# A change to a kernel

A Trainium2 kernel in raw Bass. Each change is traced through the code before it is run; then its result is given, and at the end why.

## The inputs

From the reference program:

~~~python
kernel_name = 'mk_flamingo_gated_d1_seqx_r8_3ce19a'
~~~

The reference program's inputs, by name, type and shape:

~~~text
x: float32 [64, 64, 128]
ctx_1024: float32 [64, 64, 128]
mask_Bx1xS2_if1: int32 [64, 1, 64]
g_xattn: float32 [1]
g_ffn: float32 [1]
L0_xattn_Wq: float32 [128, 128]
L0_xattn_bq: float32 [128]
L0_xattn_Wk: float32 [128, 128]
L0_xattn_bk: float32 [128]
L0_xattn_Wv: float32 [128, 128]
L0_xattn_bv: float32 [128]
L0_xattn_Wo: float32 [128, 128]
L0_xattn_bo: float32 [128]
L0_ffn_W1: float32 [8, 128, 512]
L0_ffn_b1: float32 [8, 512]
L0_ffn_W2: float32 [8, 512, 128]
L0_ffn_b2: float32 [8, 128]
L0_ffn_Wr: float32 [128, 8]
L0_ffn_br: float32 [8]
~~~

## The kernel

This version passes the check below. Parts that the changes do not touch are left out, as marked.

~~~python
import math
from contextlib import ExitStack
import numpy as np
import concourse.bass as bass
from concourse import mybir
F32 = mybir.dt.float32
F16 = mybir.dt.float16
I32 = mybir.dt.int32
ALU = mybir.AluOpType
ACT = mybir.ActivationFunctionType
AX = mybir.AxisListType
PE_ENGINE, SP_ENGINE = mybir.EngineType.PE, mybir.EngineType.SP
P = 128
B, S, D = 64, 64, 128
H, HD = 16, 8
T = B * S // P
NE, FF = 8, 512
FC = FF // P
NS = T + NE - 1
NA = 4
STK = 32
ROW_MASK = 25
MASKED = -60000.0
SCALE = 1.0 / math.sqrt(HD)
EPS = 1e-5
OUT_OF_RANGE = 8192
RING = 4
GOT = 20
W_SCALE = 64.0
QX = D + NE
ROW = 144
R_LOGIT, R_MEAN, R_VAR, R_STD, R_GATE, R_ID = 128, 136, 137, 138, 139, 140
CAP = 33 * P
SORTED = NE * CAP + P
GRP = 4
CHUNKS = ((0, 4), (4, 8), (8, 16), (16, 24), (24, 32))
GROUPS = ((0, 6), (6, 13), (13, 20), (20, 27), (27, 32))
EARLY = 2
SPLIT = GROUPS[EARLY][1]
N1 = math.ceil((SPLIT * P - NE * (P - 1)) / P)
N2 = NS - N1
PACK = 8
W1N, W2N = math.ceil(N1 / PACK), math.ceil(N2 / PACK)
F0 = SPLIT + 14
STEPS = F0 + NS + 3
FRING = 20
C_ID, C_COS, C_SIN, C_IOTA, C_REV, C_POW, C_EPS, C_OCT, NCF = 0, 128, 136, 144, 184, 192, 193, 194, 202
K_ID, K_TRI, K_ONE, K_EXP, K_SEL, K_BASE, NCH = 0, 128, 256, 384, 1408, 2432, 2440
def constants():
    f = np.zeros((P, NCF), np.float32)
    h = np.zeros((P, NCH), np.float16)
    r = np.arange(P)
    f[:, C_ID:C_ID + P] = np.eye(P)
    half = HD // 2
    div = np.exp(np.arange(half, dtype=np.float32) * np.float32(-(math.log(10000.0) / half)))
    ang = (np.arange(S, dtype=np.float32)[:, None] * div[None, :]).astype(np.float32)
    cos, sin = np.cos(ang.astype(np.float64)), np.sin(ang.astype(np.float64))
    c = np.repeat(cos, 2, axis=1)
    s = np.stack([-sin, sin], axis=-1).reshape(S, HD)
    f[:, C_COS:C_COS + HD] = np.tile(c, (P // S, 1))
    f[:, C_SIN:C_SIN + HD] = np.tile(s, (P // S, 1))
    f[:, C_IOTA:C_IOTA + NS] = np.arange(NS)[None, :]
    f[:, C_REV:C_REV + NE] = NE - np.arange(NE)[None, :]
    f[:, C_POW] = -0.5
    f[:, C_EPS] = EPS
    f[:, C_OCT:C_OCT + PACK] = 8.0 ** np.arange(PACK)[None, :]
    h[:, K_ID:K_ID + P] = np.eye(P)
    h[:, K_TRI:K_TRI + P] = r[:, None] < r[None, :]
    h[:, K_ONE:K_ONE + P] = 1
    e = h[:, K_EXP:K_EXP + NE * P].reshape(P, NE, P)
    for i in range(NE):
        e[i, i, :] = 1
        e[32 + i, i, :] = 1
    sel = h[:, K_SEL:K_SEL + 8 * P].reshape(P, 8, P)
    for j in range(8):
        for hh in range(2):
            sel[2 * j + hh, j, S * hh:S * hh + S] = -1
    h[:, K_BASE:K_BASE + NE] = (CAP // P) * np.arange(NE)[None, :]
    ids = (P * np.arange(T)[None, :] + r[:, None]).astype(np.int32)
    return f, h, ids
def wait(eng, sem, n):
    if n > 0:
        eng.wait_ge(sem, n)
def alone(eng, passed):
    eng.sem_inc(passed, 1)
def build(nc, x, ctx_t, mask, g_x, g_f, Wq, bq, Wk, bk, Wv, bv, Wo, bo, W1, W1r, W2, b2, Wr, br,
          x_t, WoN, const_f, const_h, const_i, rows, out):
    stack = ExitStack()
    with stack:
        def sb(name, shape, dt=F32):
            return stack.enter_context(nc.sbuf_tensor(name, shape, dt))
        def sem(name):
            return stack.enter_context(nc.semaphore(name))
        cf = sb("cf", [P, NCF])
        ch = sb("ch", [P, NCH], F16)
        ids = sb("ids", [P, T], I32)
        ident = cf[:, C_ID:C_ID + P]
        cos_t = cf[:, C_COS:C_COS + HD]
        sin_t = cf[:, C_SIN:C_SIN + HD]
        ident_h = ch[:, K_ID:K_ID + P]
        tri_h = ch[:, K_TRI:K_TRI + P]
        ones_h = ch[:, K_ONE:K_ONE + P]
        exp_h = ch[:, K_EXP:K_EXP + NE * P].rearrange("p (e n) -> p e n", e=NE)
        sel_h = ch[:, K_SEL:K_SEL + 8 * P].rearrange("p (j n) -> p j n", j=8)
        base_h = ch[:, K_BASE:K_BASE + NE]
        pick = exp_h[:, 0, :]
        avg = sb("avg", [P, P])
        wq_t = sb("wq_t", [P, D])
        wk_t = sb("wk_t", [P, D])
        wr_n = sb("wr_n", [P, NE])
        wqx = sb("wqx", [P, QX])
        wkv = sb("wkv", [P, 2 * D])
        id_wr = sb("id_wr", [P, QX])
        wo_t = sb("wo_t", [P, D])
        wo_n = sb("wo_n", [P, D])
        wo_x = sb("wo_x", [P, QX])
        bq_bc = sb("bq_bc", [P, D])
        bk_f = sb("bk_f", [P, D])
        bk_h = sb("bk_h", [P, D], F16)
        bv_bc = sb("bv_bc", [P, D])
        bo_col = sb("bo_col", [P, 1])
        c_tmp = sb("c_tmp", [P, D])
        c_col = sb("c_col", [P, 3])
        c_bc = sb("c_bc", [P, D])
        c_h = sb("c_h", [P, QX], F16)
        gates = sb("gates", [P, 2])
        tg = sb("tg", [P, 2])
        warm = sb("warm", [P, 3, 2])
        mask_i = sb("mask_i", [P, T], I32)
        mask_f = sb("mask_f", [P, T])
        mask_s = sb("mask_s", [P, T])
        mask_b = sb("mask_b", [P, T])
        br_bc = sb("br_bc", [P, NE])
        w1_f = sb("w1_f", [P, 2, FF])
        w1_h = sb("w1_h", [P, NE, FF], F16)
        w1_l = sb("w1_l", [P, NE, FF], F16)
        w2_f = sb("w2_f", [P, NE, FC, D])
        w1_r = sb("w1_r", [P, 2, FF])
        b2_f = sb("b2_f", [P, D])
        b2_h = sb("b2_h", [P, D], F16)
        x_all = sb("x_all", [P, T, ROW])
        x_int = x_all[:, :, :].bitcast(I32)
        xt_all = sb("xt_all", [P, T, P])
        ct_all = sb("ct_all", [P, T, P])
        st6 = sb("st6", [P, 2, 6])
        mv = sb("mv", [P, T, 2])
        rvar = sb("rvar", [P, T, 1])
        rstd = sb("rstd", [P, T, 1])
        qk = sb("qk", [P, 2, 2 * D])
        rot = sb("rot", [P, 2, 2 * D])
        rot_s = sb("rot_s", [P, 2, 2 * D])
        WIN = 2 * H * STK + 8
        stk = sb("stk", [P, 2, WIN], F16)
        kT = sb("kT", [P, 2, NA, P], F16)
        qT = sb("qT", [P, RING, NA, P], F16)
        kbd = sb("kbd", [P, RING, 2, 2 * NA, 2, S], F16)
        vx = sb("vx", [P, RING, 2, 8, 32])
        mx = sb("mx", [P, 2, P], F16)
        mxT = sb("mxT", [P, 2, P], F16)
        pr = sb("pr", [P, 2, 8, 2, S])
        rden = sb("rden", [P, 2, H])
        on = sb("on", [P, 2, D])
        onT = sb("onT", [P, 2, P])
        st6b = sb("st6b", [P, 2, 6])
        rvar2 = sb("rvar2", [P, T, 1])
        logit = sb("logit", [P, T, NE])
        lmax = sb("lmax", [P, T])
        ldif = sb("ldif", [P, T, NE])
        lexp = sb("lexp", [P, T, NE])
        lsum = sb("lsum", [P, T])
        gate = sb("gate", [P, T])
        eq = sb("eq", [P, T, NE])
        cand = sb("cand", [P, T, NE])
        cmax = sb("cmax", [P, T])
        oh = sb("oh", [P, T + len(GROUPS) + 1, NE], F16)
        place = sb("place", [P, T, NE])
        dest_i = sb("dest_i", [P, T], I32)
        end_i = sb("end_i", [P, NE], I32)
        end_f = sb("end_f", [P, 2, NE])
        n_f = sb("n_f", [P, NE])
        n_i = sb("n_i", [P, 2, 2, NE], I32)
        full = sb("full", [P, 2, NE])
        base = sb("base", [P, 2, 2, 4 + NE])
        started = sb("started", [P, NE + 1])
        done = sb("done", [P, NE])
        room = sb("room", [P, NE - 1])
        jump = sb("jump", [P, 2, NE - 1])
        te_c = sb("te_c", [1, (W1N + W2N) * PACK, NE - 1])
        te_q = sb("te_q", [1, W1N + W2N, PACK, NE - 1])
        off_c = sb("off_c", [1, NS, NE - 1])
        te_w = sb("te_w", [1, W1N + W2N], I32)
        first = sb("first", [1, NS])
        off_f = sb("off_f", [1, 2, NS])
        off_i = sb("off_i", [1, NS], I32)
        blank = sb("blank", [P, ROW])
        blank_i = blank[:, :].bitcast(I32)
        got = sb("got", [P, GOT, ROW])
        got_i = got[:, :, :].bitcast(I32)
        z = sb("z", [P, 2, D])
        gT = sb("gT", [P, 2, 2, P], F16)
        hT = sb("hT", [P, 2, FC, P])
        fin = sb("fin", [P, FRING, D])
        ps = [stack.enter_context(nc.psum_tensor(f"ps{i}", [P, 1024], F32)) for i in range(4)]
        bank = [ps[i // 2][:, 512 * (i % 2):512 * (i % 2) + 512] for i in range(8)]
        ps_st = ps[0]
        ps_s = ps[1]
        ps_onT = bank[4][:, 0:P]
        ps_op = bank[4][:, P:P + QX]
        ps_rank = bank[4][:, 272:272 + 8 * NE]
        ps_end = bank[4][:, 344:344 + NE]
        ps_stk = bank[5].bitcast(F16)
        ps_mx = bank[5].bitcast(F16)[:, 0:P]
        ps_q = bank[6][:, 0:D]
        ps_lx = bank[6][:, D:QX]
        ps_qx = bank[6][:, 0:QX]
        ps_kv = bank[6][:, 2 * D:4 * D]
        ps_o = bank[7][:, 0:2 * P]
        s_wq, s_wkv, s_wr, s_const, s_cf, s_mk, s_qb, s_kb, s_vo, s_late, s_bld, s_ids = (sem(n) for n in (
            "wq_loaded", "wkv_loaded", "wr_loaded", "const16_loaded", "const32_loaded", "mask_loaded", "query_bias_loaded",
            "key_bias_loaded", "output_weights_loaded", "late_weights_loaded", "expert_biases_loaded", "ids_loaded"))
        s_x = [sem(f"x_loaded{c}") for c in range(len(CHUNKS))]
        s_xt = [sem(f"columns_loaded{c}") for c in range(len(CHUNKS))]
        s_w1ld = [sem(f"w1_loaded{i}") for i in range(2)]
        s_w2ld, s_w1c, s_w1hi, s_w1lo = (sem(n) for n in ("w2_loaded", "w1_last_row_taken_off", "w1_hi_made", "w1_lo_made"))
        (s_avg, s_kz, s_z0, s_z1, s_bq, s_mn, s_mb, s_means, s_wc, s_ks, s_tg, s_prep, s_c, s_cs, s_bh, s_idc,
         s_blank, s_oh0, s_wow) = (sem(n) for n in (
             "averager_made", "kbd_zeroed", "biases_zeroed", "stacks_zeroed", "key_bias_split", "mask_steps", "mask_made",
             "means_made", "weights_centred", "key_weights_scaled", "gates_ready", "setup_steps",
             "output_bias_made", "output_bias_split", "expert_biases_split", "ids_copied", "blank_rows_made",
             "count_base_ready", "output_router_scaled"))
        s_vz, s_v1, s_kz2, s_cz = sem("value_buffers_zeroed"), sem("value_ones_made"), sem("kbd_second_half_zeroed"), sem("output_bias_zeroed")
        s_wox, s_const2, s_idw, s_zb = sem("output_router_made"), sem("selectors_loaded"), sem("identity_copied"), sem("expert_biases_zeroed")
        kbd_ld = [sem(f"kbd_loaded{i}") for i in range(RING)]
        (bn_s, bn_a, rv1, rs1, qkv_done, qe_ev, lx_ev, k_ev, v_ev, rope1, rope2, rope_done, hi_done, lo_done, mrow,
         stk_done, kT_ev, qT_ev, s_done, mx_done, mxT_done, mxT_ev, st_done, p_rdy, pv_done, rden_done,
         on_done, onT_done, onT_ev, op_done, x2_done, bn2_s, bn2_a) = (sem(n) for n in (
             "stats", "mean_var", "var_eps", "rstd_made", "projected", "q_scaled", "router_part_copied", "k_copied", "v_copied",
             "rope_cos", "rope_sin", "rope_made", "hi_made", "lo_made", "mask_row_made", "stacks_transposed",
             "kT_copied", "qT_copied", "scores_made", "max_made", "max_transposed", "max_copied", "scoresT_made",
             "probs_made", "pv_made", "rden_made", "o_normalised", "on_transposed", "on_copied",
             "attn_projected", "x2_made", "stats2", "mean_var2"))
        (g_var, g_std, g_step, g_dif, g_exp, g_oh, g_sum, g_rank, g_dest, g_gate, g_end, g_endi, g_off, g_te, g_read) = (
            sem(n) for n in (
                "route_var_eps", "route_rstd", "route_step", "route_differences", "route_exp", "route_onehot",
                "route_counted", "route_ranks", "route_places", "route_gates", "route_ends", "route_ends_copied",
                "tile_offsets", "tile_experts", "route_ranks_read"))
        r_logit, r_first, r_dest = (sem(n) for n in ("route_logit_steps", "route_first_steps", "route_place_steps"))
        g_sent = [sem("early_rows_scattered"), sem("late_rows_scattered")]
        g_fill = sem("blank_rows_stored")
        sp_passed, pool_passed, act_passed = sem("sp_passed"), sem("pool_passed"), sem("act_passed")
        f_z, f_T, f_hi, f_lo, f_h, f_gelu, f_y, f_fin = (sem(n) for n in (
            "ffn_normalised", "ffn_transposed", "ffn_hi", "ffn_lo", "ffn_hidden", "ffn_gelu", "ffn_y", "ffn_final"))
        f_got = [sem(f"ffn_pair_loaded{i}") for i in range(GOT // 2)]
        f_st = [sem(f"ffn_pair_scattered{i}") for i in range(FRING // 2)]
        ct_d = ctx_t.rearrange("d (t n) -> d t n", n=P)
        xt_d = x_t.rearrange("d (t n) -> d t n", n=P)
        x_d = x.rearrange("b s d -> (b s) d").rearrange("(t p) d -> p t d", p=P)
        out_d = out.rearrange("b s d -> (b s) d")
        vec = lambda a: a.rearrange("(o n) -> o n", o=1)
        def chunk_of(t):
            return next(c for c, (a, b) in enumerate(CHUNKS) if a <= t < b)
        def heads(a, first, n):
            return a[:, first:first + n * STK].rearrange("p (h r) -> p h r", r=STK)
        def q_stack(par):
            return heads(stk[:, par, :], 0, H)
        def k_stack(par):
            return heads(stk[:, par, :], H * STK + 8, H)
        def over_h(a, n):
            return a.rearrange("p (o d) -> p o d", o=1).broadcast_to([P, n, HD])
        def pipeline(step):
            for i in range(STEPS):
                step(i)
        def live(t):
            return 0 <= t < T
        def tile(u):
            return 0 <= u < NS
        def t_bank(u):
            return 6 if u < 3 else 6 + u % 2
        def y_bank(u):
            return (5, 0, 1)[u % 3]
        def pair(u):
            return (u + N1 % 2) // 2
        def pair_count(u, ring):
            return 16 * sum(1 for v in range(NS) if pair(v) % ring == pair(u) % ring and pair(v) <= pair(u))
        def out_step(u):
            return min(max(max(SCATTER_AT) + 1 + u // 2, F0 + 4 + u), STEPS - 1)
        def used(which, u):
            return max((v + 1 for v in range(u) if which(v) == which(u)), default=0)
        def sum_at(g):
            return (GROUPS[g][0] if g < len(GROUPS) else T) + g
        def oh_at(g):
            return slice(sum_at(g) + 1, sum_at(g + 1))
        GROUP_AT = {b - 1 + 6: g for g, (a, b) in enumerate(GROUPS)}
        STATS_AT = {i: (4 + 2 * i, 5 + 2 * i) if i < 4 else (i + 8,) for i in range(T - 8)}
        RSTD_AT = {1: 1, 3: 2, 7: 3, 11: 4, 15: 5, 19: 6, 23: 7}
        SCATTER_AT = {**{i: 1 for i in (*range(15, 21), *range(22, 32))}, 32: 4, 36: 3, 37: 4, 41: 3, 42: 2}
        DRAIN_AT = (46, 58, 70)
        EXPERT_AT = {4 + 3 * e: e for e in range(NE)}
        block = stack.enter_context(nc.Block())
        @block.sync
        def _(sp):
            sp.dma_start(wq_t[:, :], Wq).then_inc(s_wq, 16)
            sp.dma_start(wr_n[:, :], Wr).then_inc(s_wr, 16)
            a, b = CHUNKS[0]
            sp.dma_start(x_all[:, a:b, 0:D], x_d[:, a:b, :]).then_inc(s_x[0], 16)
            sp.dma_start(wk_t[:, :], Wk).then_inc(s_wkv, 16)
            sp.dma_start(mask_i[:, :], mask).then_inc(s_mk, 16)
            sp.wait_ge(s_z0, 1)
            for r in (0, 32):
                sp.dma_start(bk_f[r:r + 1, :], vec(bk)).then_inc(s_kb, 16)
            sp.dma_start(bq_bc[:, :], vec(bq).partition_broadcast(P)).then_inc(s_qb, 16)
            sp.dma_start(ch[:, K_EXP + P:], const_h[:, K_EXP + P:]).then_inc(s_const2, 16)
            a, b = CHUNKS[1]
            sp.dma_start(x_all[:, a:b, 0:D], x_d[:, a:b, :]).then_inc(s_x[1], 16)
            sp.dma_start(wo_t[:, :], Wo).then_inc(s_vo, 16)
            sp.dma_start(wo_n[:, :], WoN).then_inc(s_vo, 16)
            sp.dma_start(bv_bc[:, :], vec(bv).partition_broadcast(P)).then_inc(s_vo, 16)
            sp.dma_start(bo_col[:, :], bo.rearrange("(p o) -> p o", o=1)).then_inc(s_vo, 16)
            sp.dma_start(gates[:, 0:1], vec(g_x).partition_broadcast(P)).then_inc(s_late, 16)
            sp.dma_start(gates[:, 1:2], vec(g_f).partition_broadcast(P)).then_inc(s_late, 16)
            sp.dma_start(br_bc[:, :], vec(br).partition_broadcast(P)).then_inc(s_late, 16)
            a, b = CHUNKS[2]
            sp.dma_start(x_all[:, a:b, 0:D], x_d[:, a:b, :]).then_inc(s_x[2], 16)
            def rows_of(c):
                a, b = CHUNKS[c]
                sp.dma_start(x_all[:, a:b, 0:D], x_d[:, a:b, :]).then_inc(s_x[c], 16)
            def columns_of(c):
                a, b = CHUNKS[c]
                sp.dma_start(xt_all[:, a:b, :], xt_d[:, a:b, :]).then_inc(s_xt[c], 16)
            def context_of(c):
                a, b = CHUNKS[c]
                sp.dma_start(ct_all[:, a:b, :], ct_d[:, a:b, :]).then_inc(s_xt[c], 16)
            def step(i):
                t = i - 1
                if live(t):
                    s, par = t % RING, t % 2
                    sp.wait_ge(kT_ev, t + 1)
                    alone(sp, sp_passed)
                    if t < RING:
                        sp.wait_ge(s_kz if t < 2 else s_kz2, 1)
                        alone(sp, sp_passed)
                    wait(sp, st_done, t - RING + 1)
                    alone(sp, sp_passed)
                    for g in range(4):
                        r = slice(STK * g, STK * g + STK)
                        sp.dma_start(kbd[r, s, g // 2, :, g % 2, :],
                                     kT[r, par, :, :].rearrange("p a (b k) -> p (a b) k", b=2)).then_inc(kbd_ld[s], 16)
                if i in (3, 9, 15):
                    columns_of(2 + (i - 3) // 6)
                if i in (5, 11, 17):
                    context_of(2 + (i - 5) // 6)
                if i in (6, 12):
                    rows_of(3 + (i - 6) // 6)
                if i == 2:
                    sp.dma_start(ids[:, :], const_i).then_inc(s_ids, 16)
                if i == 14:
                    sp.wait_ge(s_zb, 1)
                    alone(sp, sp_passed)
                    for r in (0, 32):
                        sp.dma_start(b2_f[r:r + NE, :], b2).then_inc(s_bld, 16)
                if i in EXPERT_AT:
                    e = EXPERT_AT[i]
                    wait(sp, s_w1lo, e - 1)
                    alone(sp, sp_passed)
                    sp.dma_start(w1_f[:, e % 2, :], W1[e, :, :]).then_inc(s_w1ld[e % 2], 16)
                    sp.dma_start(w1_r[:, e % 2, :], W1r[e, :, :]).then_inc(s_w1ld[e % 2], 16)
                    sp.dma_start(w2_f[:, e, :, :], W2[e, :, :].rearrange("(c p) d -> p c d", p=P)).then_inc(s_w2ld, 16)
            pipeline(step)
            def row_tile(t, slot, offset):
                wait(sp, f_fin, t - GOT + 1)
                alone(sp, sp_passed)
                if t >= GOT:
                    u = t - GOT
                    sp.wait_ge(f_st[pair(u) % (FRING // 2)], pair_count(u, FRING // 2))
                    alone(sp, sp_passed)
                sp.dma_start(got[:, slot, :], rows[bass.ds(offset, P), :]).then_inc(f_got[pair(t) % (GOT // 2)], 16)
            def offsets(t, b):
                return nc.values_load_multi_w_load_instructions(
                    off_i[0:1, t:min(t + 8, b)], engines=[SP_ENGINE], min_val=0, max_val=SORTED - P,
                    skip_runtime_bounds_check_because="a tile starts in the region of its expert or on the last blank rows")[1]
            def row_tiles(a, b, offs):
                for t in range(a, b):
                    if t > a and (t - a) % 8 == 0:
                        offs = offsets(t, b)
                    row_tile(t, t % GOT, offs[(t - a) % 8])
            sp.wait_ge(g_off, 1)
            alone(sp, sp_passed)
            offs = offsets(0, N1)
            sp.wait_ge(g_sent[0], 16 * SPLIT)
            alone(sp, sp_passed)
            row_tiles(0, N1, offs)
            sp.wait_ge(s_blank, 2)
            sp.wait_ge(g_endi, 1)
            alone(sp, sp_passed)
            ends = nc.values_load_multi_w_load_instructions(
                end_i[0:1, 0:NE], engines=[SP_ENGINE], min_val=0, max_val=SORTED - P,
                skip_runtime_bounds_check_because="an expert's region starts at CAP * e and takes at most T * P rows")[1]
            for e in range(NE):
                sp.dma_start(rows[bass.ds(ends[e], P), :], blank[:, :]).then_inc(g_fill, 16)
            sp.wait_ge(g_off, 2)
            alone(sp, sp_passed)
            offs = offsets(N1, NS)
            sp.wait_ge(g_sent[1], 16 * (T - SPLIT))
            alone(sp, sp_passed)
            sp.wait_ge(g_fill, 16 * NE)
            alone(sp, sp_passed)
            row_tiles(N1, NS, offs)
        @block.gpsimd
        def _(pool):
            pool.memset(avg[:, :], 1.0 / P).then_inc(s_avg, 1)
            pool.memset(vx[:, :, :, :, :], 0.0).then_inc(s_vz, 1)
            pool.memset(kbd[:, 0:2, :, :, :, :], 0.0).then_inc(s_kz, 1)
            pool.wait_ge(s_cf, 16)
            def rstd_of(c):
                ts = slice(c * GRP, (c + 1) * GRP)
                pool.wait_ge(rv1, c + 1)
                pool.tensor_tensor(rstd[:, ts, :], rvar[:, ts, :],
                                   cf[:, C_POW:C_POW + 1].rearrange("p (o n) -> p o n", o=1).broadcast_to([P, GRP, 1]),
                                   ALU.pow).then_inc(rs1, 1)
            def rstd2_of(g):
                a, b = GROUPS[g]
                pool.wait_ge(g_var, g + 1)
                pool.tensor_tensor(x_all[:, a:b, R_STD:R_STD + 1], rvar2[:, a:b, :],
                                   cf[:, C_POW:C_POW + 1].rearrange("p (o n) -> p o n", o=1).broadcast_to([P, b - a, 1]),
                                   ALU.pow).then_inc(g_std, 1)
            rstd_of(0)
            sent = [0]
            def scatter():
                t = sent[0]
                g = next(n for n, (a, b) in enumerate(GROUPS) if a <= t < b)
                pool.wait_ge(g_dest, g + 1)
                pool.wait_ge(g_gate, g + 1)
                alone(pool, pool_passed)
                pool.indirect_dma_start(
                    out=rows, out_offset=bass.IndirectOffsetOnAxis(ap=dest_i[:, t:t + 1], axis=0),
                    in_=x_all[:, t, :], in_offset=None,
                    bounds_check=SORTED - 1, oob_is_err=False).then_inc(g_sent[t >= SPLIT], 16)
                sent[0] += 1
            def step(i):
                t = i - 1
                if live(t):
                    par = t % 2
                    pool.wait_ge(hi_done, 2 * t + 2)
                    wait(pool, stk_done, t - 1)
                    f = rot[:, par, :].rearrange("p (h d) -> p h d", d=HD)
                    win = heads(stk[:, par, :], 0, 2 * H)
                    pool.tensor_tensor(win[:, :, 16:24], f, win[:, :, 8:16], ALU.subtract).then_inc(lo_done, 1)
                if i >= T and i in GROUP_AT:
                    rstd2_of(GROUP_AT[i])
                for _ in range(SCATTER_AT.get(i, 0)):
                    scatter()
                t = i
                if live(t):
                    par = t % 2
                    pool.wait_ge(qe_ev, t + 1)
                    pool.wait_ge(k_ev, t + 1)
                    wait(pool, hi_done, 2 * t - 2)
                    wait(pool, lo_done, t - 1)
                    f = qk[:, par, :].rearrange("p (h d) -> p h d", d=HD)
                    swapped = qk[:, par, :].rearrange("p (c two) -> p c two", two=2)[:, :, ::-1]
                    sin_p = sin_t.rearrange("p (o c two) -> p o c two", o=1, two=2).broadcast_to([P, 2 * H, HD // 2, 2])
                    pool.tensor_tensor(rot[:, par, :].rearrange("p (h d) -> p h d", d=HD), f, over_h(cos_t, 2 * H),
                                       ALU.mult).then_inc(rope1, 1)
                    pool.tensor_tensor(rot_s[:, par, :].rearrange("p (h c two) -> p h c two", c=HD // 2, two=2),
                                       qk[:, par, :].rearrange("p (h c two) -> p h c two", c=HD // 2, two=2)[:, :, :, ::-1],
                                       sin_p, ALU.mult).then_inc(rope2, 1)
                    pool.wait_ge(rope2, t + 1)
                    pool.tensor_tensor(rot[:, par, :], rot[:, par, :], rot_s[:, par, :], ALU.add).then_inc(rope_done, 1)
                if i in RSTD_AT:
                    rstd_of(RSTD_AT[i])
                if i < T and i in GROUP_AT:
                    rstd2_of(GROUP_AT[i])
                if i == 4:
                    pool.memset(blank[:, :], 0.0).then_inc(s_blank, 1)
                    pool.wait_ge(s_blank, 1)
                    pool.memset(blank_i[:, R_ID:R_ID + 1], OUT_OF_RANGE).then_inc(s_blank, 1)
                    pool.memset(x_all[:, :, R_ID:ROW], 0.0).then_inc(s_idc, 1)
                if i in DRAIN_AT:
                    pool.drain()
                for u in range(NS):
                    if out_step(u) != i:
                        continue
                    pool.wait_ge(f_fin, u + 1)
                    alone(pool, pool_passed)
                    pool.indirect_dma_start(
                        out=out_d, out_offset=bass.IndirectOffsetOnAxis(ap=got_i[:, u % GOT, R_ID:R_ID + 1], axis=0),
                        in_=fin[:, u % FRING, :], in_offset=None,
                        bounds_check=B * S - 1, oob_is_err=False).then_inc(f_st[pair(u) % (FRING // 2)], 16)
            pipeline(step)
            pool.drain()
            for s in range(FRING // 2):
                pool.wait_ge(f_st[s], 16 * sum(1 for u in range(NS) if pair(u) % (FRING // 2) == s))
        @block.scalar
        def _(act):
            a, b = CHUNKS[0]
            act.dma_start(xt_all[:, a:b, :], xt_d[:, a:b, :]).then_inc(s_xt[0], 16)
            act.dma_start(ct_all[:, a:b, :], ct_d[:, a:b, :]).then_inc(s_xt[0], 16)
            act.dma_start(wkv[:, D:2 * D], Wv).then_inc(s_wkv, 16)
            act.dma_start(cf[:, :], const_f).then_inc(s_cf, 16)
            act.dma_start(ch[:, 0:K_EXP + P], const_h[:, 0:K_EXP + P]).then_inc(s_const, 16)
            a, b = CHUNKS[1]
            act.dma_start(xt_all[:, a:b, :], xt_d[:, a:b, :]).then_inc(s_xt[1], 16)
            act.dma_start(ct_all[:, a:b, :], ct_d[:, a:b, :]).then_inc(s_xt[1], 16)
            act.wait_ge(s_wkv, 32)
            act.activation(wkv[:, 0:D], wk_t[:, :], ACT.Copy, scale=W_SCALE).then_inc(s_ks, 1)
            def gate_exponential(g):
                a, b = GROUPS[g]
                act.wait_ge(g_dif, g + 1)
                act.activation(lexp[:, a:b, :], ldif[:, a:b, :], ACT.Exp).then_inc(g_exp, 1)
            def step(i):
                t = i - 4
                if live(t):
                    act.wait_ge(st_done, t + 1)
                    wait(act, pv_done, t - 1)
                    act.activation(pr[:, t % 2, :, :, :].rearrange("p j b q -> p (j b q)"), ps_st[:, :], ACT.Exp,
                                   scale=SCALE).then_inc(p_rdy, 1)
                if t == T - 1:
                    act.activation(warm[:, 0, :], gates[:, :], ACT.Gelu)
                t = i - 3
                if live(t):
                    act.wait_ge(mxT_done, t + 1)
                    wait(act, st_done, t - 1)
                    act.activation(mxT[:, t % 2, :], ps_mx, ACT.Copy).then_inc(mxT_ev, 1)
                u = i - F0
                if tile(u):
                    act.wait_ge(f_T, u + 1)
                    wait(act, f_h, u - 1)
                    act.activation(gT[:, u % 2, 0, :], bank[t_bank(u)][:, 0:P], ACT.Copy).then_inc(f_hi, 1)
                t = i
                if live(t):
                    par, s = t % 2, t % RING
                    act.wait_ge(qe_ev, t + 1)
                    act.activation(x_all[:, t, R_LOGIT:R_LOGIT + NE], ps_lx, ACT.Copy).then_inc(lx_ev, 1)
                    if t == 0:
                        act.wait_ge(s_mb, 2)
                    wait(act, rope2, t - 1)
                    act.activation(qk[:, par, D:2 * D], ps_kv[:, 0:D], ACT.Identity, scale=mask_s[:, t:t + 1]).then_inc(k_ev, 1)
                    if t == 0:
                        act.wait_ge(s_z1, 5)
                    wait(act, stk_done, t - 1)
                    act.activation(k_stack(par)[:, :, ROW_MASK], mask_b[:, t:t + 1].broadcast_to([P, H]), ACT.Copy
                                   ).then_inc(mrow, 1)
                if i == 3:
                    act.wait_ge(s_late, 48)
                    act.activation(tg[:, :], gates[:, :], ACT.Tanh).then_inc(s_tg, 1)
                t = i - 1
                if live(t):
                    act.wait_ge(stk_done, t + 1)
                    if t >= 2:
                        act.wait_ge(kbd_ld[(t - 2) % RING], ((t - 2) // RING + 1) * 64)
                    act.activation(kT[:, t % 2, :, :].rearrange("p a n -> p (a n)"), ps_stk[:, NA * P:2 * NA * P], ACT.Copy
                                   ).then_inc(kT_ev, 1)
                    wait(act, st_done, t - RING + 1)
                    act.activation(qT[:, t % RING, :, :].rearrange("p a n -> p (a n)"), ps_stk[:, 0:NA * P], ACT.Copy
                                   ).then_inc(qT_ev, 1)
                t = i
                if live(t):
                    s = t % RING
                    wait(act, pv_done, t - RING + 1)
                    if t == 0:
                        act.wait_ge(s_v1, 2)
                    v_ps = ps_kv[:, D:2 * D].rearrange("p (j hh d) -> p j hh d", hh=2, d=HD)
                    for b in range(2):
                        for hh in range(2):
                            act.activation(vx[64 * hh:64 * hh + 64, s, b, :, 16 * hh:16 * hh + HD],
                                           v_ps[64 * b:64 * b + 64, :, hh, :], ACT.Copy).then_inc(v_ev, 1)
                t = i - 5
                if live(t):
                    act.wait_ge(onT_done, t + 1)
                    wait(act, op_done, t - 1)
                    act.activation(onT[:, t % 2, :], ps_onT, ACT.Copy).then_inc(onT_ev, 1)
                if i - 2 in EXPERT_AT:
                    e = EXPERT_AT[i - 2]
                    act.wait_ge(s_w1c, e + 1)
                    act.activation(w1_h[:, e, :], w1_f[:, e % 2, :], ACT.Copy, scale=W_SCALE).then_inc(s_w1hi, 1)
                if i - 2 in GROUP_AT and i - 2 < max(GROUP_AT):
                    gate_exponential(GROUP_AT[i - 2])
                u = i - F0 - 1
                if tile(u):
                    act.wait_ge(f_h, u + 1)
                    wait(act, f_y, u - 1)
                    act.activation(hT[:, u % 2, :, :].rearrange("p c n -> p (c n)"), bank[2 + u % 2], ACT.Gelu,
                                   scale=1.0 / W_SCALE).then_inc(f_gelu, 1)
                if i == max(GROUP_AT) + 1:
                    act.activation(warm[:, 1, :], gates[:, :], ACT.Exp)
                    gate_exponential(GROUP_AT[i - 1])
                    act.activation(warm[:, 2, :], gates[:, :], ACT.Gelu)
            pipeline(step)
        @block.tensor
        def _(pe):
            pe.wait_ge(s_wq, 16)
            pe.wait_ge(s_wr, 16)
            pe.wait_ge(s_avg, 1)
            pe.matmul(bank[0][:, 0:D], avg[:, :], wq_t[:, :], start=True, stop=True)
            pe.matmul(bank[0][:, D:QX], avg[:, :], wr_n[:, :], start=True, stop=True).then_inc(s_means, 1)
            def rank_of(g):
                a, b = GROUPS[g]
                n = b - a
                pe.wait_ge(g_oh, g + 1)
                pe.wait_ge(g_sum, g + 1)
                wait(pe, g_read, g)
                o = ps_rank[:, 0:n * NE].rearrange("p (t e) -> p t e", e=NE)
                pe.matmul(o, tri_h, oh[:, oh_at(g), :], start=True, stop=False)
                for m in range(n - 1):
                    k = n - 1 - m
                    pe.matmul(o[:, m + 1:n, :], ones_h,
                              oh[:, sum_at(g) + 1 + m:sum_at(g) + 2 + m, :].broadcast_to([P, k, NE]), start=False, stop=False)
                mm = pe.matmul(o, ones_h, oh[:, sum_at(g):sum_at(g) + 1, :].broadcast_to([P, n, NE]), start=False, stop=True)
                if g in (EARLY, len(GROUPS) - 1):
                    mm = pe.matmul(ps_end, ones_h, oh[:, sum_at(g + 1), :], start=True, stop=True)
                mm.then_inc(g_rank, 1)
            experts, words = {}, {}
            def expert_numbers(u):
                if u in (0, N1):
                    a, b = (0, W1N) if u < N1 else (W1N, W1N + W2N)
                    pe.wait_ge(g_te, 1 if u < N1 else 2)
                    words.update(enumerate(nc.values_load_multi_w_load_instructions(
                        te_w[0:1, a:b], engines=[PE_ENGINE], min_val=0, max_val=8 ** PACK - 1,
                        skip_runtime_bounds_check_because="eight digits of 0 to 7, each a sum of seven comparisons")[1]))
                v = u if u < N1 else u - N1
                experts[u] = pe.snap((words[v // PACK] >> (3 * (v % PACK))) & 7)
            def rows_transposed(u):
                if u == 0:
                    pe.wait_ge(s_w1lo, NE)
                    pe.wait_ge(s_w2ld, 16 * NE)
                    pe.wait_ge(s_bh, 3)
                    pe.wait_ge(v_ev, 4 * T)
                if u == 3:
                    pe.wait_ge(on_done, T)
                pe.wait_ge(f_z, u + 1)
                if u < 6:
                    wait(pe, f_lo, used(t_bank, u))
                pe.transpose(bank[t_bank(u)][:, 0:P], z[:, u % 2, :], ident).then_inc(f_T, 1)
# ... lines 634 to 662 left out
            def weighted_values(i):
                t = i - 4
                if live(t):
                    s, par = t % RING, t % 2
                    pe.wait_ge(p_rdy, t + 1)
                    pe.wait_ge(v_ev, t * 4 + 4)
                    wait(pe, on_done, t)
                    for j in range(8):
                        for b in range(2):
                            mm = pe.matmul(ps_o[S * b:S * b + S, 32 * j:32 * j + 32], pr[:, par, j, b, :], vx[:, s, b, j, :],
                                           start=True, stop=True)
                    mm.then_inc(pv_done, 1)
# ... lines 675 to 690 left out
            def normalised_turned(i):
                t = i - 5
                if live(t):
                    if t == 0:
                        pe.wait_ge(s_cs, 2)
                    pe.wait_ge(on_done, t + 1)
                    wait(pe, x2_done, t)
                    if i - 3 in GROUP_AT:
                        pe.wait_ge(g_read, GROUP_AT[i - 3] + 1)
                    pe.transpose(ps_onT, on[:, t % 2, :], ident).then_inc(onT_done, 1)
            def step(i):
# ... lines 702 to 758 left out
                if i < F0:
                    score_stack(i)
                if i - 2 in GROUP_AT:
                    if live(i - 5):
                        pe.wait_ge(onT_ev, i - 4)
                    else:
                        pe.wait_ge(x2_done, T)
                    rank_of(GROUP_AT[i - 2])
                t = i - 5
                if live(t):
# ... lines 769 to 788 left out
        def _(dve):
# ... lines 790 to 798 left out
            def stats_of(t):
                if t == CHUNKS[chunk_of(t)][0]:
                    dve.wait_ge(s_x[chunk_of(t)], 16)
                dve.bn_stats(st6[:, t % 2, :], x_all[:, t, 0:D]).then_inc(bn_s, 1)
                dve.wait_ge(bn_s, t + 1)
                dve.bn_aggr(mv[:, t, :], st6[:, t % 2, :]).then_inc(bn_a, 1)
                if t % GRP == GRP - 1:
                    dve.wait_ge(bn_a, t + 1)
                    ts = slice(t + 1 - GRP, t + 1)
                    dve.tensor_scalar(rvar[:, ts, :], mv[:, ts, 1:2], EPS, None, ALU.add).then_inc(rv1, 1)
# ... lines 809 to 847 left out
            def output_bias_halves():
                dve.wait_ge(s_c, 1)
                dve.wait_ge(s_cz, 1)
                dve.tensor_copy(c_h[up, :], bank[4][up, P:P + QX]).then_inc(s_cs, 1)
                dve.wait_ge(s_cs, 1)
                dve.tensor_tensor(c_h[low, :], bank[4][low, P:P + QX], c_h[low, :], ALU.subtract).then_inc(s_cs, 1)
            def expert_biases():
                dve.wait_ge(s_bld, 32)
                dve.tensor_copy(b2_h[:, :], b2_f[:, :]).then_inc(s_bh, 1)
                dve.wait_ge(s_bh, 1)
                lo = slice(32, 32 + NE)
                dve.tensor_tensor(b2_h[lo, :], b2_f[lo, :], b2_h[lo, :], ALU.subtract).then_inc(s_bh, 1)
                dve.memset(z[:, :, D - 1:D], 1.0).then_inc(s_bh, 1)
            steps = [0]
            def then(ins):
                steps[0] += 1
                ins.then_inc(g_step, 1)
                dve.wait_ge(g_step, steps[0])
            def over_e(a, n):
                return a.rearrange("p (t o) -> p t o", o=1).broadcast_to([P, n, NE])
            def over_t(a, n):
                return a.rearrange("p (o e) -> p o e", o=1).broadcast_to([P, n, NE])
            def group(g):
                a, b = GROUPS[g]
                return slice(a, b), b - a
            def route_var(g):
                ts, n = group(g)
                dve.wait_ge(bn2_a, GROUPS[g][1])
                dve.tensor_scalar(rvar2[:, ts, :], x_all[:, ts, R_VAR:R_VAR + 1], EPS, None, ALU.add).then_inc(g_var, 1)
            def route_scaled(g):
                ts, n = group(g)
                dve.wait_ge(g_std, g + 1)
                dve.tensor_tensor(logit[:, ts, :], x_all[:, ts, R_LOGIT:R_LOGIT + NE],
                                  x_all[:, ts, R_STD:R_STD + 1].broadcast_to([P, n, NE]), ALU.mult).then_inc(r_logit, 1)
            def route_logits(g):
                ts, n = group(g)
                if g == 0:
                    dve.wait_ge(s_late, 48)
                    dve.wait_ge(s_cf, 16)
                dve.wait_ge(r_logit, 3 * g + 1)
                dve.tensor_tensor(logit[:, ts, :], logit[:, ts, :], over_t(br_bc[:, :], n), ALU.add).then_inc(r_logit, 1)
            def route_max(g):
                ts, n = group(g)
                dve.wait_ge(r_logit, 3 * g + 2)
                dve.tensor_reduce(lmax[:, ts], logit[:, ts, :], AX.X, ALU.max).then_inc(r_logit, 1)
            def route_dif(g):
                ts, n = group(g)
                dve.wait_ge(r_logit, 3 * g + 3)
                dve.tensor_tensor(ldif[:, ts, :], logit[:, ts, :], over_e(lmax[:, ts], n), ALU.subtract).then_inc(g_dif, 1)
            def route_cand(g):
                ts, n = group(g)
                dve.wait_ge(g_dif, g + 1)
                dve.scalar_tensor_tensor(out=cand[:, ts, :], in0=ldif[:, ts, :], scalar=0.0,
                                         in1=over_t(cf[:, C_REV:C_REV + NE], n), op0=ALU.is_ge, op1=ALU.mult
                                         ).then_inc(r_first, 1)
            def route_first(g):
                ts, n = group(g)
                dve.wait_ge(r_first, 2 * g + 1)
                dve.tensor_reduce(cmax[:, ts], cand[:, ts, :], AX.X, ALU.max).then_inc(r_first, 1)
            def route_onehot(g):
                ts, n = group(g)
                dve.wait_ge(r_first, 2 * g + 2)
                dve.tensor_tensor(oh[:, oh_at(g), :], cand[:, ts, :], over_e(cmax[:, ts], n), ALU.is_equal).then_inc(g_oh, 1)
            def route_count(g):
                dve.wait_ge(g_oh, g + 1)
                wait(dve, g_sum, g)
                with nc.allow_low_precision(reason="whole numbers up to 33 * 8 + 32"):
                    dve.tensor_reduce(oh[:, sum_at(g + 1), :], oh[:, sum_at(g):sum_at(g + 1), :].rearrange("p t e -> p e t"),
                                      AX.X, ALU.add).then_inc(g_sum, 1)
            def route_place(g):
                ts, n = group(g)
                dve.wait_ge(g_rank, g + 1)
                if g == EARLY:
                    dve.tensor_copy(end_f[:, 0, :], ps_end).then_inc(g_end, 1)
                dve.tensor_tensor(place[:, ts, :], ps_rank[:, 0:n * NE].rearrange("p (t e) -> p t e", e=NE),
                                  oh[:, oh_at(g), :], ALU.mult).then_inc(g_read, 1)
            def route_dest(g):
                ts, n = group(g)
                dve.wait_ge(g_read, g + 1)
                with nc.allow_low_precision(reason="a row number, one whole number and seven zeros"):
                    dve.tensor_reduce(dest_i[:, ts], place[:, ts, :], AX.X, ALU.add).then_inc(g_dest, 1)
            def route_ends(g):
                dve.wait_ge(g_rank, g + 1)
                dve.tensor_copy(end_i[:, :], ps_end).then_inc(g_endi, 1)
                dve.tensor_copy(end_f[:, 1, :], ps_end).then_inc(g_end, 1)
            def route_sum(g):
                ts, n = group(g)
                dve.wait_ge(g_exp, g + 1)
                dve.tensor_reduce(lsum[:, ts], lexp[:, ts, :], AX.X, ALU.add).then_inc(r_dest, 1)
            def route_recip(g):
                ts, n = group(g)
                dve.wait_ge(r_dest, 2 * g + 1)
                dve.reciprocal(gate[:, ts], lsum[:, ts]).then_inc(r_dest, 1)
            def route_gates(g):
                ts, n = group(g)
                dve.wait_ge(r_dest, 2 * g + 2)
                dve.tensor_scalar(x_all[:, ts, R_GATE], gate[:, ts], tg[:, 1:2], None, ALU.mult).then_inc(g_gate, 1)
            def prefix_sums(k):
                for n in range(3):
                    d = 1 << n
                    p, q = base[:, k, n % 2, :], base[:, k, 1 - n % 2, :]
                    then(dve.tensor_tensor(q[:, 4:4 + NE], p[:, 4:4 + NE], p[:, 4 - d:4 - d + NE], ALU.add))
            def tile_counts(k):
                dve.wait_ge(g_end, k + 1)
                then(dve.scalar_tensor_tensor(out=n_f[:, :], in0=base_h, scalar=-float(P), in1=end_f[:, k, :],
                                              op0=ALU.mult, op1=ALU.add))
                then(dve.tensor_scalar(n_i[:, k, 0, :], n_f[:, :], float(k * (P - 1)), None, ALU.add))
                then(dve.tensor_scalar(n_i[:, k, 1, :], n_i[:, k, 0, :], 7, None, ALU.arith_shift_right))
                then(dve.tensor_copy(full[:, k, :], n_i[:, k, 1, :]))
            def tile_starts(k):
                if k == 0:
                    dve.tensor_copy(base[:, k, 0, 5:4 + NE], full[:, k, 0:NE - 1])
                    then(dve.tensor_scalar(jump[:, k, :], full[:, k, 0:NE - 1], -float(P), float(CAP), ALU.mult, ALU.add))
                else:
                    dve.tensor_tensor(base[:, k, 0, 5:4 + NE], full[:, k, 0:NE - 1], done[:, 0:NE - 1], ALU.subtract)
                    then(dve.scalar_tensor_tensor(out=jump[:, k, :], in0=full[:, k, 0:NE - 1], scalar=-float(P),
                                                  in1=room[:, :], op0=ALU.mult, op1=ALU.add))
                prefix_sums(k)
            def og(a, n):
                return a.rearrange("p (o n) -> p o n", o=1).broadcast_to([1, n, NE - 1])
            def table_span(k):
                a, b = ((0, N1), (N1, NS))[k]
                wa = (0, W1N)[k]
                n = b - a
                return n, slice(a, b), slice(wa * PACK, wa * PACK + n)
            def tile_starts_compared(k):
                n, ts, tc = table_span(k)
                then(dve.tensor_tensor(te_c[:, tc, :],
                                       cf[0:1, C_IOTA:C_IOTA + n].rearrange("p (n o) -> p n o", o=1).broadcast_to([1, n, NE - 1]),
                                       og(base[0:1, k, 1, 5:4 + NE], n), ALU.is_ge))
                then(dve.tensor_tensor(off_c[:, ts, :], te_c[:, tc, :], og(jump[0:1, k, :], n), ALU.mult))
            def tile_offsets(k):
                n, ts, tc = table_span(k)
                then(dve.tensor_reduce(off_f[:, 0, ts], off_c[:, ts, :], AX.X, ALU.add))
                if k == 0:
                    dve.scalar_tensor_tensor(out=off_i[:, ts], in0=cf[0:1, C_IOTA:C_IOTA + n], scalar=float(P),
                                             in1=off_f[:, 0, ts], op0=ALU.mult, op1=ALU.add).then_inc(g_off, 1)
                else:
                    then(dve.tensor_tensor(off_f[:, 1, ts], first[:, ts], off_f[:, 0, ts], ALU.add))
                    dve.tensor_scalar(off_i[:, ts], off_f[:, 1, ts], end_f[0:1, k, NE - 1:NE], None, ALU.min).then_inc(g_off, 1)
            def tile_experts(k):
                wa, wb = ((0, W1N), (W1N, W1N + W2N))[k]
                nw = wb - wa
                then(dve.tensor_tensor(te_q[:, wa:wb, :, :],
                                       te_c[:, wa * PACK:wb * PACK, :].rearrange("p (w j) e -> p w j e", j=PACK),
                                       cf[0:1, C_OCT:C_OCT + PACK].rearrange("p (w j e) -> p w j e", w=1, e=1
                                                                             ).broadcast_to([1, nw, PACK, NE - 1]), ALU.mult))
                with nc.allow_low_precision(reason="whole numbers below 8 ** 8"):
                    dve.tensor_reduce(te_w[:, wa:wb], te_q[:, wa:wb, :, :].rearrange("p w j e -> p w (j e)"), AX.X, ALU.add
                                      ).then_inc(g_te, 1)
            def tiles_begun():
                then(dve.tensor_scalar(started[:, 0:NE], base[:, 0, 1, 4:4 + NE], float(N1), None, ALU.min))
                then(dve.tensor_tensor(done[:, :], started[:, 1:NE + 1], started[:, 0:NE], ALU.subtract))
                dve.tensor_scalar(room[:, :], done[:, 1:NE], float(P), float(CAP), ALU.mult, ALU.add)
                then(dve.tensor_scalar(first[:, N1:NS], cf[0:1, C_IOTA:C_IOTA + N2], done[0:1, 0:1], float(P), ALU.add, ALU.mult))
# ... lines 1003 to 1016 left out
            def normalised(i):
                t = i - 5
                if live(t):
                    dve.wait_ge(pv_done, t + 1)
                    wait(dve, on_done, t - 1)
                    o_ps = ps_o.rearrange("p (h c) -> p h c", c=16)
                    dve.reciprocal(rden[:, t % 2, :], o_ps[:, :, HD]).then_inc(rden_done, 1)
                    dve.wait_ge(rden_done, t + 1)
                    wait(dve, onT_done, t - 1)
                    dve.tensor_tensor(on[:, t % 2, :].rearrange("p (h d) -> p h d", d=HD), o_ps[:, :, 0:HD],
                                      rden[:, t % 2, :].rearrange("p (h o) -> p h o", o=1).broadcast_to([P, H, HD]),
                                      ALU.mult).then_inc(on_done, 1)
            def sum_with_x(i):
                t = i - 6
                if live(t):
                    dve.wait_ge(op_done, t + 1)
                    dve.wait_ge(lx_ev, t + 1)
                    dve.tensor_tensor(x_all[:, t, 0:QX], ps_op, x_all[:, t, 0:QX], ALU.add).then_inc(x2_done, 1)
            def sum_stats(i):
                t = i - 6
                if live(t):
                    dve.wait_ge(x2_done, t + 1)
                    dve.bn_stats(st6b[:, t % 2, :], x_all[:, t, 0:D]).then_inc(bn2_s, 1)
                    dve.wait_ge(bn2_s, t + 1)
                    dve.bn_aggr(x_all[:, t, R_MEAN:R_MEAN + 2], st6b[:, t % 2, :]).then_inc(bn2_a, 1)
                if i in GROUP_AT:
                    route_var(GROUP_AT[i])
            def step(i):
                before, after, third = (GROUP_AT.get(i - n) for n in (1, 2, 3))
                normalised(i)
                if i >= F0:
                    sum_with_x(i)
                    sum_stats(i)
                    if i == F0 + 1 and third is not None:
                        route_place(third)
                    expert_rows(i)
# ... lines 1053 to 1070 left out
                if i < F0:
                    sum_with_x(i)
                if third is not None and i > T + 6:
                    route_sum(third)
                    route_recip(third)
                    route_gates(third)
                if third is not None and i != F0 + 1:
                    route_place(third)
                if i < F0:
# ... lines 1080 to 1082 left out
                if after is not None:
                    route_cand(after)
                if third is not None and i <= T + 6:
                    route_sum(third)
                if third is not None:
                    route_dest(third)
                if third is not None and i > T + 6:
                    route_ends(third)
                for t in STATS_AT.get(i, ()):
# ... lines 1092 to 1094 left out
                if after is not None:
                    route_first(after)
                if third is not None and i <= T + 6:
                    route_recip(third)
                if before is not None:
                    route_max(before)
                if after is not None:
                    route_onehot(after)
                if third is not None and i <= T + 6:
                    route_gates(third)
                if before is not None:
# ... lines 1106 to 1109 left out
                if live(t):
                    dve.wait_ge(s_done, t + 1)
                    wait(dve, mxT_done, t - 1)
                    dve.tensor_reduce(mx[:, t % 2, 0:H], ps_s[:, :].rearrange("p (h k) -> p h k", k=S), AX.X, ALU.max
                                      ).then_inc(mx_done, 1)
                t = i
# ... lines 1116 to 1150 left out
                if i == F0 - 2:
                    tiles_begun()
                last = max(GROUP_AT) + 3
                if i == last:
                    tile_counts(1)
# ... lines 1156 to 1174 left out
_INS = ['x', 'ctx_1024', 'mask_Bx1xS2_if1', 'g_xattn', 'g_ffn', 'L0_xattn_Wq', 'L0_xattn_bq', 'L0_xattn_Wk',
        'L0_xattn_bk', 'L0_xattn_Wv', 'L0_xattn_bv', 'L0_xattn_Wo', 'L0_xattn_bo', 'W1_rows', 'W1_last_row',
        'L0_ffn_W2', 'L0_ffn_b2', 'L0_ffn_Wr', 'L0_ffn_br']
def kernel(**inputs):
# ... lines 1179 to 1192 left out
    for name in _INS + ["x_t", "WoN"] + list(tables):
        a = np.ascontiguousarray(laid[name] if name in laid else inputs[name])
        arrays[f"in_{name}"] = a
        args.append(nc.dram_tensor(f"in_{name}", a.shape, mybir.dt.from_np(a.dtype), kind="ExternalInput").ap())
    rows = nc.dram_tensor("rows", (SORTED, ROW), F32, kind="Internal").ap()
    out = nc.dram_tensor("out_0", (B, S, D), F32, kind="ExternalOutput").ap()
# ... lines 1199 to 1202 left out
~~~

## The check

Each version is built for the chip and then run in the instruction-level simulator with its race detector on. The run must end, and the outputs must be finite and agree with the reference within bounds. A version can fail by a data race, a semaphore race, a deadlock, NaN or inf, wrong values, a read of memory that it has not written, or a refusal by the build. The simulator fills memory that was never written with NaN and refuses most reads of bytes that still belong to an earlier tile.

## Change 1, to the kernel above

~~~diff
--- before.py
+++ after.py
@@ -34,7 +34,7 @@
 SORTED = NE * CAP + P
 GRP = 4
 CHUNKS = ((0, 4), (4, 8), (8, 16), (16, 24), (24, 32))
-GROUPS = ((0, 6), (6, 13), (13, 20), (20, 27), (27, 32))
+GROUPS = ((0, 6), (6, 13), (13, 20), (20, 27), (27, 31), (31, 32))
 EARLY = 2
 SPLIT = GROUPS[EARLY][1]
 N1 = math.ceil((SPLIT * P - NE * (P - 1)) / P)
@@ -293,7 +293,7 @@
         GROUP_AT = {b - 1 + 6: g for g, (a, b) in enumerate(GROUPS)}
         STATS_AT = {i: (4 + 2 * i, 5 + 2 * i) if i < 4 else (i + 8,) for i in range(T - 8)}
         RSTD_AT = {1: 1, 3: 2, 7: 3, 11: 4, 15: 5, 19: 6, 23: 7}
-        SCATTER_AT = {**{i: 1 for i in (*range(15, 21), *range(22, 32))}, 32: 4, 36: 3, 37: 4, 41: 3, 42: 2}
+        SCATTER_AT = {**{i: 1 for i in (*range(15, 21), *range(22, 32))}, 32: 4, 36: 3, 37: 4, 40: 4, 41: 1}
         DRAIN_AT = (46, 58, 70)
         EXPERT_AT = {4 + 3 * e: e for e in range(NE)}
         block = stack.enter_context(nc.Block())
~~~

### Trace

1. Diff, in order.
   - Hunk 1 splits (27, 32) into (27, 31) and (31, 32), so `len(GROUPS)` goes from 5 to 6. This touches `oh`, `sum_at`, every per-group semaphore, `ps_rank`, `ps_end`, `end_i` and `end_f`.
   - Hunk 2 changes the `SCATTER_AT` tail to 40: 4, 41: 1. This touches the Pool order, `g_sent[1]` and `out_step`.

2. Constants. `SPLIT` stays 20, N1 = ceil(1544/128) = 13, F0 = 34 and `STEPS` = 76. `GROUP_AT` becomes {11:0, 18:1, 25:2, 32:3, 36:4, 37:5}; formerly the last entry was 37:4. `oh` has 32+6+1 = 39 rows, and the last sum sits at `sum_at(6)` = 38, so it fits.

3. Do the scatters still add up? 6 + 10 + 4 + 3 + 4 + 4 + 1 = 32. Step 40 sends tiles 27 to 30 and waits `g_dest`, `g_gate` >= 5, which DVE step 39 supplies (third = GROUP_AT[36] = 4, with gates made there because 39 > 38). Step 41 sends tile 31 on count 6, from DVE step 40. `g_sent[1]` still reaches 16*12. `out_step(0)` is max(42, 38) = 42, after the last scatter. No cycle appears on Pool.

4. Does adjacency of groups 4 and 5 break the ACT or PE chain? `route_var` runs at DVE 36 and 37; Pool's `rstd2_of` follows at 36 and 37, before that step's scatters. In ACT step 38, `i - 2` = 36 < 37 gives `gate_exponential(4)`, then `i == max(GROUP_AT) + 1` gives `gate_exponential(5)`; the order matches counts 5 and 6. PE ranks group 4 at step 38 and group 5 at 39. `rank_of(5)` waits `g_read` >= 5, made by `route_place(4)` at DVE 39, so `ps_rank` is not overwritten early. For n = 1 the inner loop is empty and the operands have one column group. `route_count` is called on an omitted line, so its exact place is not shown. These chains advance.

5. Which groups write the ends? PE has `if g in (EARLY, len(GROUPS) - 1)`: only groups 2 and 5 write `ps_end`. DVE has `if third is not None and i > T + 6: route_ends(third)`. Steps above 38 with a third group were only step 40 before. They are now 39 (group 4) and 40 (group 5), so `route_ends` runs twice.

6. At step 39 `route_ends(4)` waits `g_rank` >= 5 and copies `ps_end`. Does it read the final counts? No: group 4 did not write them. It reads group 2's early ends. `rank_of(5)` waits `g_oh` >= 6, and `route_onehot(5)` comes later in DVE step 39 than `route_ends(4)`, so the PE write follows this read in the queue's order. The copy puts early ends into `end_i`, raises `g_endi` to 1 and `g_end` to 2. At step 40 `route_ends(5)` writes `end_i` again, `g_endi` to 2, `g_end` to 3.

7. Who reads `end_i`? SP runs `sp.wait_ge(g_endi, 1)` and then loads `end_i[0:1, 0:NE]`. The first increment already meets the wait. Is anything holding the DVE's second write until SP has read? `route_ends(5)` waits only `g_rank` >= 6; no printed DVE wait in it depends on SP's load. Is SP held until the second write? Its preceding waits are `g_off` 1, `g_sent[0]`, `s_blank` and slot waits; `row_tiles(0, 13)` stays below `GOT` = 20, so `f_fin` does not hold it. The SP read and the second DVE write of `end_i` are unordered.

8. Consequence in DRAM. With early ends, SP stores 128 blank rows per expert starting where group 3 onward scatters its rows. The blank stores wait for `g_endi` and not for `g_sent[1]`, so blanks and late scatters overlap in `rows` without order. The Trainium skill says that DMAs on the shared engines are ordered only by completion semaphores, so real rows may be erased as well.

9. `tile_counts(1)` at `last` = 40 waits `g_end` >= 2. That count was met at step 39, while the value it needs in `end_f[:, 1, :]` comes from the copy raising it to 3. The skill warns that a same-engine Vector read after write needs a semaphore, so this read is also not covered. Omitted lines of `step` lie between, but the wait threshold is printed.

10. Ranking. Steps 7 to 9 are accesses to `end_i`, `rows` and `end_f` left unordered on every schedule by a premature `route_ends(4)`. Wrong values, from blanks over live rows, would follow if the race were not reported. The waits remain satisfiable, so a hang is not expected. The forecast is a data race, with wrong values as the second possibility.

Verdict before the run: it fails with a data race (chance of passing: 3 in 100).

### Result

The version failed with a data race.

~~~text
RaceCondition: Single-core race (core 0)
WRITE(rows) without proper synchronization with prior op WRITE(rows) that updates late_rows_scattered to 16, but this WRITE only waited on late_rows_scattered >= 0. Both are SDMA packets (numbered per (queue, engine) ring, over the whole run, in the order their producers registered them): prior is packet #20 on SWDGE queue 0 (qPoolDynamic) engine 0; current is packets on HWDGE queue of SP (qSPDynamicHW) engines 0,1,2,3,4,5,6,7,8,9,10,11,12,13,14,15 (#194 on engine 0): different DMA queues, and nothing but a waited semaphore orders packets across queues. Remedy: wait the earlier DMA's semaphore [cut]
Prior Instruction I-1334 :  PL DMACopy out=[dt.float32@rows_set:[[144, 33920], [1, 144]]] in=[dt.float32@x_all_set+2880:[[4608, 128], [1, 144]], dt.int32@dest_i_set+20:[[32, 128], [1, 1]], R[Pool_val_33919_1332]] queue=qPoolDynamic mode=Copy oob_is_err=False cce_op=AluOpType.bypass single_packet=False ant_dge_precooked=False  update:S[late_rows_scattered]+=16
Current Instruction I-516 :  SP DMACopy out=[dt.float32@rows_set:R[SP_tmp_514][[144, 128], [1, 144]], R64[SP_bcreg1_lo:SP_bcreg1_hi]] in=[dt.float32@blank_set:[[144, 128], [1, 144]], R64[SP_bcreg1_lo:SP_bcreg1_hi]] queue=qSPDynamicHW mode=Copy oob_is_err=True cce_op=AluOpType.bypass single_packet=False ant_dge_precooked=True  update:S[blank_rows_stored]+=16
~~~

## Trying a fix

Steps 5 to 8 found this: `route_ends(4)` raises `g_endi` at step 39, so SP's blank stores (I-516) start from premature ends. They cover rows that I-1334 scatters for tile 20, with `late_rows_scattered` waited only to 0. Only the last group may publish final ends; waiting for both increments would keep step 9's early `g_end`.

~~~diff
--- before.py
+++ after.py
@@ -1087,5 +1087,5 @@
                 if third is not None:
                     route_dest(third)
-                if third is not None and i > T + 6:
+                if third == len(GROUPS) - 1:
                     route_ends(third)
                 for t in STATS_AT.get(i, ()):
~~~

Only `route_ends(5)` runs, at step 40 after `g_rank` reaches 6, so `end_i` is written once and holds final ends. Blank rows then begin past every scattered row, and `g_end` is 2 exactly when `end_f[:, 1, :]` is ready. Group 4's gates keep their place at step 39. The remaining risk is a wait cycle or a count in left-out lines, with groups 4 and 5 now one step apart; the printed counts advance in order, so passing is likely. Chance of passing: 90 in 100.

The patched version passed the check.

The run confirms that one call of `route_ends`, on the final counts, satisfies the check with the six groups and both hunks kept. It was not run on a chip. The patch cures the fault, adds no wait and gives up no part of the change. The forecast's "past every scattered row" is too wide: each blank store begins past the rows of its own expert, and the regions of later experts lie beyond it.

## Why change 1 failed

The rule is that a wait for at least 1 takes the first increment of `g_endi`, so that increment has to stand for the final counts. The guard `i > T + 6` stood for the last group only while step 40 alone met it.

The blank stores do not wait for `g_sent[1]`, in the passing kernel either. There, disjoint addresses protected them, because each final end lies past the rows scattered for its expert.

A chip would be harmed: the DMA page of the Trainium skill says that nothing but a completion semaphore orders DMAs on different queues, so blanks may replace real rows, and the rows after the final ends may stay unfilled.

The trace in hindsight. The forecast was right. Step 5 decided it by finding that `route_ends` runs twice; steps 6 and 8 carried it to the overlapping blank stores that the message names. The result bears out the condition of step 8, that SP stores from early ends; it does not show whether real rows were erased.

The second write of `end_i` in step 7 and the too-low `g_end` threshold in step 9 were not reported. The patched version has neither, since `route_ends` runs once and brings `g_end` to 2. Step 9 rests partly on left-out lines, because one intervening Vector instruction there would also remove the stale read on a chip. Step 8 did not say that the missing `g_sent[1]` wait also stands in the passing kernel, harmless there by address.

To carry over. When a table of groups gets another entry, evaluate each step-number guard such as `i > T + 6` for the new steps, and check that a block meant for the last group still runs once and after the counts it copies are final.
